# A change to a kernel

A Trainium2 kernel in Tile. Each change is traced through the code before it is run; then its result is given, and at the end why.

## The inputs

The reference program's inputs, by name, type and shape:

~~~text
x: float32 [1, 256, 512]
ctx_2048: float32 [1, 4096, 512]
L0_xattn_wq: float32 [512, 2048]
L0_xattn_wk: float32 [512, 512]
L0_xattn_wv: float32 [512, 512]
L0_xattn_wo: float32 [2048, 512]
L0_xattn_wk_ctx: float32 [512, 512]
L0_xattn_wv_ctx: float32 [512, 512]
L0_xattn_q_norm_w: float32 [128]
L0_xattn_k_norm_w: float32 [128]
L0_attn_W_in: float32 [2320, 512]
L0_attn_conv_w: float32 [1280, 4]
L0_attn_conv_b: float32 [1280]
L0_attn_dt_bias: float32 [16]
L0_attn_A_log: float32 [16]
L0_attn_D: float32 [16]
L0_attn_norm_weight: float32 [1024]
L0_attn_W_out: float32 [512, 1024]
L0_ffn_gate_w: float32 [512, 32]
L0_ffn_wg: float32 [32, 512, 192]
L0_ffn_wu: float32 [32, 512, 192]
L0_ffn_wd: float32 [32, 192, 512]
L0_ffn_sg: float32 [512, 384]
L0_ffn_su: float32 [512, 384]
L0_ffn_sd: float32 [384, 512]
~~~

## The kernel

This version passes the check below. Parts that the changes do not touch are left out, as marked.

~~~python
from contextlib import ExitStack, nullcontext
import numpy as np
import concourse.bass as bass
import concourse.tile as tile
from concourse import mybir
from concourse.ap import dram_disjoint_views
from concourse.masks import make_identity
from concourse._compat import with_exitstack
FP = mybir.dt.float32
U32 = mybir.dt.uint32
I32 = mybir.dt.int32
AF = mybir.ActivationFunctionType
ALU = mybir.AluOpType
AX = mybir.AxisListType
PSUM = bass.MemoryType.PSUM
P = 128
L = 256
NT = L // P
DM = 512
KD = DM // P
T = 4096
CK = 512
NC = T // CK
NH = 16
NKV = 4
REP = NH // NKV
HD = 128
# ... lines 28 to 33 left out
DIT = DI // P
# ... lines 35 to 55 left out
HEAD = 4
# ... lines 57 to 65 left out
def perceiver_layer(ctx: ExitStack, tc: tile.TileContext, a: dict, out: bass.AP):
    nc = tc.nc
    V, S, G, TE = nc.vector, nc.scalar, nc.gpsimd, nc.tensor
# ... lines 69 to 87 left out
    V.tensor_reduce(nb, nw, AX.X, ALU.max, apply_absolute_value=True)
# ... lines 89 to 112 left out
    def layer(ctx, bounded):
# ... lines 114 to 130 left out
        def carve(tl, *shapes):
# ... lines 132 to 134 left out
            for shape in shapes:
# ... lines 136 to 142 left out
                out.append(v)
            assert at <= tl.shape[1]
            return out
        def ring(views):
            state = [0]
            def take():
                state[0] += 1
                return views[(state[0] - 1) % len(views)]
            return take
# ... lines 152 to 169 left out
        def turn_xn(t, tp, halves=False):
            for k in range(KD):
                TE.transpose(tp[:, k * P:(k + 1) * P], xn[:, t, k * P:(k + 1) * P], ident)
            for copy, ks in (((V.tensor_copy, slice(0, KD // 2)), (S.copy, slice(KD // 2, KD))) if halves else
                             ((V.tensor_copy, slice(0, KD)),)):
                turned = copy(xT[:, ks, t * P:(t + 1) * P], tp.rearrange("p (k n) -> p k n", k=KD)[:, ks])
            return turned
        def project(ps, lhs, rhs_of):
            for k in range(KD):
                last = TE.matmul(ps, lhs(k), rhs_of(k), start=(k == 0), stop=(k == KD - 1))
            return last
# ... lines 181 to 188 left out
        ps_tp = pool("ps_tp", 1 if bounded else 2, space=PSUM)
        ps_mm = pool("ps_mm", 2, space=PSUM)
        ps_sc = pool("ps_sc", 3 if bounded else 1, space=PSUM)
# ... lines 192 to 194 left out
        def load_ctx(c):
            ct = ctxp.tile([P, CK // P, KD, P], FP, tag="ctx", name="ctx")
            with tc.issue_after(settled[0]) if c == 2 else nullcontext():
# ... lines 198 to 209 left out
        def head_squares(raw, apart=False):
            sq = (xn[:, 1, :].rearrange("p (h d) -> p h d", h=REP) if apart else
                  ps_tp.tile([P, REP, HD], FP, tag="tp", name="sq"))
# ... lines 213 to 216 left out
        def turn_heads(dst, src, by, room=(krp, "tr")):
# ... lines 218 to 232 left out
        def context_tiles(c):
# ... lines 234 to 238 left out
            def key_transpose(i):
                tp = (ps_sc if bounded else ps_tp).tile([P, NKV, P], FP, tag="sc" if bounded else "tp", name="kTp")
                raw = raws.pop(i)
                for h in range(NKV):
                    TE.transpose(tp[:, h, :], raw[:, h, :], ident)
                if bounded:
                    S.copy(kT[:, :, i * P:(i + 1) * P], tp)
                else:
                    S.activation(kT[:, :, i * P:(i + 1) * P], tp, AF.Copy, scale=kw_col)
# ... lines 248 to 257 left out
        def fast_weights(sums):
# ... lines 259 to 284 left out
            fast["quads"], fast["sets"] = ring([q0, q1]), ring(carve(ctx0, *[(4, P)] * 4))
# ... lines 286 to 296 left out
        def first_step(sums):
# ... lines 298 to 303 left out
            def bank(held=False):
                p, tag = (ps_mm, "mm") if held or not bounded else (ps_sc, "sc")
                return p.tile([P, 512], FP, tag=tag, name="ps_first")
            def product(ps, lhs, rhs, j, start=True):
                for k in range(2):
                    TE.matmul(ps, lhs[:, j, k, :], rhs[:, k, :], start=(start and k == 0), stop=(k == 1),
                              skip_group_check=True)
                return ps
# ... lines 312 to 318 left out
            def p1(j):
                x[j] = product(bank(True), a11, b11, j)
                S.copy(v[:, j, :], x[j])
            def p2(j):
                product(x[j], a12, b21, j, False)
                S.copy(flat(key(j)), x.pop(j))
            def p6(j):
                V.tensor_tensor(v[:, j, :], product(bank(), S2, T2, j), v[:, j, :], ALU.add)
            def p7(j):
                V.tensor_tensor(v[:, 2 + j, :], product(bank(), S3, b12, j), v[:, j, :], ALU.add)
            def p4(j):
                V.tensor_tensor(flat(key(2 + j)), product(bank(), a22, T4, j), v[:, 2 + j, :], ALU.add)
                return key_done(2 + j)
            def p5(j):
                z[j] = product(bank(), S1, T1, j)
                V.tensor_tensor(v[:, 2 + j, :], z[j], v[:, 2 + j, :], ALU.add)
            def p3(j):
                product(z[j], S4, b22, j, False)
# ... lines 337 to 347 left out
        three = ring([(ps_mm, "mm"), (ps_mm, "mm"), (ps_tp, "tp")] if bounded else [(ps_mm, "mm")])
        def fast_steps(c, behind=None):
# ... lines 350 to 394 left out
            def product(name, weights, first, others):
                y11, t3, y21, y22, t1, t2, t4 = fast["y", weights]
                b = {}
                def bank(n):
                    p, tag = three()
                    b[n] = p.tile([P, 512], FP, tag=tag, name="ps_kv")[:, 0:Q]
                def mm(n, i, y, start):
                    if start:
                        bank(n)
                    TE.matmul(b[n], sets[name][i], y, start=start, stop=True, skip_group_check=True)
                def p1():
                    b["q"] = v01[:, 1:4] if others is None else fast["quads"]()
                    mm("x", 0, y11, True)
                    S.copy(w, b["x"])
                def p6():
                    mm("y", 4, t2, True)
                    V.tensor_tensor(u2, b["y"], w, ALU.add)
                def p2():
                    mm("x", 1, y21, False)
                    b["to"] = first(b["x"])
                def p7():
                    mm("y", 5, t3, False)
                    V.tensor_tensor(u3, b["y"], w, ALU.add)
                def p5():
                    mm("z", 3, t1, True)
                    V.tensor_tensor(b["q"][:, 2], b["z"], u3, ALU.add)
                def p4():
                    mm("o", 2, t4, True)
                    V.tensor_tensor(b["q"][:, 1], b["o"], u3, ALU.add)
                def p3():
                    mm("z", 6, y22, False)
                    V.tensor_tensor(b["q"][:, 0], b["z"], u2, ALU.add)
                    if others is not None:
                        others(b["to"], b["q"])
                    if name in coming:
                        left(*coming[name])
                return [p1, p6, p2, p7, p5, p4, p3]
# ... lines 432 to 437 left out
            turn = lambda i: (lambda: key_transpose(i))
            P1 = product("P1", "B11", lambda x: S.copy(v01[:, 0], x), None)
            P2 = product("P2", "B21", *into_keys(0, v01))
            P6 = product("P6", "T2", *into_values((v01, v01)))
            P7 = product("P7", "T3", *into_values((v23, v01)))
            P4 = product("P4", "T4", *into_keys(2, v23))
            P5 = product("P5", "T1", *into_values((v23, v23), (v01, v01)))
            P3 = product("P3", "B22", *into_values((v01, v01)))
            spaced = lambda ps, i: ps[0:2] + [keys(i)] + ps[2:4] + [keys(i + 1)] + ps[4:]
            with tc.issue_after(behind) if behind else nullcontext():
# ... lines 448 to 450 left out
            return P1 + P2 + spaced(P6, 0) + P7 + [turn(0), turn(1)] + P4 + spaced(P5, 2) + P3 + [turn(2), turn(3)]
        tab_q, tab_k, *sums = carve(oacc, (2, NT, HD), (2, NT, HD), T, T, T)
        room = carve(lacc, *[(REP, HD)] * 8)
        take_ro, take_ru = ring([room[i] for i in (0, 1, 4, 5, 7)]), ring([room[i] for i in (2, 6, 3)])
# ... lines 455 to 461 left out
        def norm_rope(ps, t, tb):
# ... lines 463 to 468 left out
            with tc.issue_after(summed.ins):
# ... lines 470 to 472 left out
            roped.append(V.tensor_tensor(o, o, u, ALU.add).ins)
            heads_done.append(G.tensor_tensor(o, o, r.unsqueeze(2).to_broadcast([P, REP, HD]), ALU.mult).ins)
# ... lines 475 to 489 left out
        for t in range(NT):
            turned = turn_xn(t, ps_sc.tile([P, 512], FP, tag="sc", name="lnT"))
        with tc.issue_after(turned.ins):
# ... lines 493 to 497 left out
        with tc.issue_after(normed.ins):
            weight_sums(*sums)
        def self_block(t, w, tb, dst):
            ps = ps_mm.tile([P, 512], FP, tag="mm", name="ps_self")
            project(ps, lambda k: xT[:, k, t * P:(t + 1) * P], lambda k: w[:, k, :])
            o = norm_rope(ps.rearrange("p (h d) -> p h d", d=HD), t, tb)
            if bounded and w is not wq[3]:
                by_blocks.append(lambda: turn_heads(dst, o, qd.pop(), (krp, "tr") if w is wq[2] else (pp, "pr")))
                return
            def turn():
                tp = ps_tp.tile([P, REP, P], FP, tag="tp", name="selfT")
                for h in range(REP):
                    TE.transpose(tp[:, h, :], o[:, h, :], ident)
                S.copy(dst, tp)
            return turn
        def self_value(t):
            ps = ps_mm.tile([P, 512], FP, tag="mm", name="ps_v0")
# ... lines 515 to 522 left out
        def behind_head(group, n=1):
            with tc.issue_after(heads_done[-1]):
                for _ in range(n):
                    next(early[group])
        def last_first():
            with tc.issue_after(roped[-1]):
# ... lines 529 to 533 left out
        for f in (of_heads[0], *key_turns[0:1], of_heads[1], *key_turns[1:2], last_first,
# ... lines 535 to 538 left out
            turn = f()
            while len(by_blocks) > (1 if f is not q[3][1] else 0):
                by_blocks.pop(0)()
            if f not in (weights_of, one, two, last_first):
                turns.append(turn)
            while len(turns) > 3:
                turn = turns.pop(0)
                if turn:
                    turn()
        turns = [turn for turn in turns if turn]
# ... lines 549 to 561 left out
        settled.append(pin(nc.sync.dma_start(by_head, a["by_head"].partition_broadcast(P))).ins)
        next(placed)
        with tc.issue_after(heads_done[-1]):
# ... lines 565 to 572 left out
        def bounded_attention(beside):
            bq = small.tile([P, 3], FP, tag="bq", name="bq", bufs=1)
            with tc.issue_after(turned.ins):
                V.tensor_reduce(bq[:, 0:1], qw_bc, AX.X, ALU.max, apply_absolute_value=True)
                V.tensor_reduce(bq[:, 1:2], kw_bc, AX.X, ALU.max, apply_absolute_value=True)
# ... lines 578 to 581 left out
            def scores(s, g, t, n):
                kT, _, r = kv[s]
                i = keys_of(s, t)[n]
                sc = ps_sc.tile([P, REP * P], FP, tag="sc", name="scT")
                scored.append(TE.matmul(sc, kT[:, g, i * P:(i + 1) * P], qT[:, t, heads4(g), :].rearrange("p h q -> p (h q)"),
                                        start=True, stop=True).ins)
# ... lines 588 to 590 left out
                S.activation(pr, sc, AF.Exp, bias=shift, scale=SCALE if r is None else r[:, i, g:g + 1])
                if s == 0 and i == t:
                    p3 = pr.rearrange("p (h q) -> p h q", q=P)
                    with tc.issue_after(masked[-1]) if masked else nullcontext():
                        masked.append(V.tensor_tensor(p3, p3, upper.unsqueeze(1).to_broadcast([P, REP, P]), ALU.mult).ins)
                if s == 0:
                    if n < t:
                        first_pr.append(pr)
# ... lines 599 to 603 left out
            def values(s, g, t, n, pr):
                _, v, _ = kv[s]
                keys = keys_of(s, t)
                i, last = keys[n], n == len(keys) - 1
                if n == 0:
                    outs[g, t] = ps_o.tile([P, REP * P], FP, tag="o", name="oT")
                TE.matmul(outs[g, t], v[:, i, g * HD:(g + 1) * HD], pr, start=(n == 0), stop=last)
                if last:
# ... lines 612 to 616 left out
                    if s == NC:
                        ps = ps_sc.tile([P, REP * P], FP, tag="sc", name="ps_l")
# ... lines 619 to 623 left out
            for s in range(NC + 1):
# ... lines 625 to 636 left out
                for n, st in enumerate(steps):
                    if s == 0 and n == 3:
                        for turn in turns:
                            turn()
                    pending.append((*st, scores(*st)))
# ... lines 642 to 644 left out
                    if len(pending) > 2:
                        with tc.issue_after(scored[-1]) if s == 0 or (s == NC and n < 4) else nullcontext():
                            values(*pending.pop(0))
                    if s < NC:
                        while done < min(len(extra), len(extra) * (n + 1) // (len(steps) - 4)):
                            with tc.issue_after(scored[-1]) if s == 1 else nullcontext():
# ... lines 651 to 657 left out
        def general_attention():
            with ExitStack() as gctx:
                stp = gctx.enter_context(tc.tile_pool(name="gstp", bufs=2))
                ps_s2 = gctx.enter_context(tc.tile_pool(name="ps_s2", bufs=1, space=PSUM))
# ... lines 662 to 666 left out
                take_pr, take_pt = ring(room[0:2]), ring(room[2:5])
# ... lines 668 to 670 left out
                for turn in turns:
                    turn()
                for s in range(NC + 1):
# ... lines 674 to 682 left out
                    for t in range(NT):
                        nk = len(keys_of(s, t))
                        width = nk * P
                        for hp in range(NH // 2):
# ... lines 687 to 689 left out
                            sc = ps_s2.tile([P, 2, CK], FP, tag="sc2", name="sc")
                            for j in range(2):
                                TE.matmul(sc[:, j, :width], qT[:, t, hp * 2 + j, :], kT[:, g, :width],
                                          start=True, stop=True)
                            if s == 0:
                                V.tensor_tensor(sc[:, :, width - P:width], sc[:, :, width - P:width],
                                                cmask.unsqueeze(1).to_broadcast([P, 2, P]), ALU.add)
                                V.tensor_reduce(st["m"][:, cols], sc[:, :, :width], AX.X, ALU.max)
                            else:
                                mx = small.tile([P, 2], FP, tag="mx", name="mx")
                                V.tensor_reduce(mx, sc[:, :, :width], AX.X, ALU.max)
# ... lines 701 to 703 left out
                            for j in range(2):
                                S.activation(pr[:, j, :width], sc[:, j, :width], AF.Exp,
                                             bias=st["neg"][:, i0 + j:i0 + j + 1], scale=SCALE,
                                             accum_out=st["sum"][:, i0 + j:i0 + j + 1])
                            if s > 0:
                                d = small.tile([P, 2], FP, tag="d", name="d")
                                V.tensor_tensor(d, stats[s - 1]["m"][:, cols], st["m"][:, cols], ALU.subtract)
                                S.activation(st["corr"][:, cols], d, AF.Exp, scale=SCALE)
                            pts = []
                            for j in range(2):
                                tp = ps_tp.tile([P, CK // P, P], FP, tag="tp", name="pT")
                                for i in range(nk):
                                    TE.transpose(tp[:, i, :], pr[:, j, i * P:(i + 1) * P], ident)
                                pt = take_pt()
                                (V.tensor_copy if j == 0 else S.copy)(pt[:, :nk, :], tp[:, :nk, :])
                                pts.append(pt)
                            pv = ps_mm.tile([P, 2, HD], FP, tag="mm", name="pv")
# ... lines 721 to 740 left out
                for t in range(NT):
                    for hq in range(NH // 4):
# ... lines 743 to 745 left out
                        tp = ps_tp.tile([P, 4, P], FP, tag="tp", name="aTp")
                        for h in range(4):
                            TE.transpose(tp[:, h, :], o_sb[:, t, hq * 4 + h, :], ident)
                        S.copy(aT[:, t, hq * 4:hq * 4 + 4, :], tp)
        ps_o = pool("ps_oT", 2, space=PSUM) if bounded else None
        m = {}
        banks = ring([(ps_mm, "mm")])
        def bank(name):
            p, tag = banks()
            return p.tile([P, 512], FP, tag=tag, name=name)
        def mamba_memory():
# ... lines 757 to 762 left out
            m["off"] = ring([o.rearrange("p h d -> p (h d)") for o in off])
# ... lines 764 to 779 left out
            S.activation(m["ea", 0], a_log, AF.Exp)
# ... lines 781 to 793 left out
        def steps_of(t):
            vdt, nab, u, z, z2, ser, dt, dA, acs = (m[n, t] for n in ("vdt", "nab", "u", "z", "z2", "ser", "dt", "dA", "acs"))
            def product():
                turn_xn(t, bank("lnT"), halves=True)
                ps = bank("ps_dt")
                project(ps[:, 0:SH], lambda k: xT[:, k, tok(t)], lambda k: m["w_bcd"][:, k, 256:272])
                V.tensor_tensor(vdt, ps[:, 0:SH], dt_bias, ALU.add)
                V.tensor_scalar(nab, vdt, -1.0, None, ALU.mult)
                V.tensor_tensor(nab, nab, vdt, ALU.min)
                S.activation(u, nab, AF.Exp)
# ... lines 804 to 815 left out
            def sums():
# ... lines 817 to 821 left out
                if t == 0:
                    V.tensor_tensor(m["decay", 0], ps[:, SH:2 * SH], acs, ALU.subtract)
                    S.activation(m["decay", 0], m["decay", 0], AF.Exp)
            return product, series, sums
        decay_begun = []
        def decays(t):
# ... lines 828 to 838 left out
            def piece(q):
                for hh in range(q * 4, q * 4 + 4):
                    begun = V.tensor_scalar(lm[:, hh, :], lm[:, hh, :], acs[:, hh:hh + 1], 0.0, ALU.subtract, ALU.min)
                    if hh == 0:
                        decay_begun.append(begun)
                with tc.issue_after(gated[-1]) if gated else nullcontext():
                    S.activation(lm[:, q * 4:q * 4 + 4, :], lm[:, q * 4:q * 4 + 4, :], AF.Exp)
                    if t > 0 and q == 3:
                        S.activation(m["e1"], m["e1"], AF.Exp)
# ... lines 848 to 872 left out
        def gates(t):
            def piece(j):
# ... lines 875 to 877 left out
                gated.append(S.activation(m["zs"][:, t, j * 512:(j + 1) * 512], ps, AF.Silu).ins)
            return [lambda j=j: piece(j) for j in range(2)]
        def tokens_back(t):
            xc, xdt = m["xc", t], m["xdt"][:, t, :]
            def piece(q):
                tp = bank("xtT")
                for i in range(4):
                    TE.transpose(tp[:, i * P:(i + 1) * P], xc[:, q * 4 + i, :], ident)
                cols = slice(q * 512, (q + 1) * 512)
                V.tensor_tensor(heads(xdt[:, cols]), heads(tp),
# ... lines 888 to 900 left out
                m["py", t, j] = py = ps_o.tile([P, REP * P], FP, tag="o", name="ps_yd")
# ... lines 902 to 905 left out
        def turn_b():
            tp = bank("b0T")[:, 0:P]
            b0 = m["b0"] = m["off"]()[:, 0:P]
            TE.transpose(tp, m["xc", 0][:, XCT - 2, :], ident)
            V.tensor_copy(b0, tp)
# ... lines 911 to 922 left out
                for i in range(4):
                    TE.matmul(po[:, tok(i)], m["s0"][:, tok(4 * j + i)], m["xc", t][:, XCT - 1, :], start=True, stop=True)
                m["off", t, j] = off = m["off"]()
                V.tensor_tensor(off, po, m["e1"][:, 4 * j:4 * j + 4, :].rearrange("p c l -> p (c l)"), ALU.mult)
            return [lambda j=j: piece(j) for j in range(2)]
        def assemble(t):
            y, yT, zs = m["y", t], m["yT", t], m["zs"][:, t, :]
            flat = lambda ap: ap.rearrange("p c l -> p (c l)")
            sq = m["xdt"][:, t, :]
            for j in range(2):
                cs = slice(4 * j, 4 * j + 4)
                G.tensor_tensor(y[:, cs, :], m["xc", t][:, cs, :], d_col[:, cs].unsqueeze(2).to_broadcast([P, 4, P]), ALU.mult)
                if t > 0:
                    G.tensor_tensor(flat(y[:, cs, :]), flat(y[:, cs, :]), m["off", t, j], ALU.add)
            for j in range(2):
                cs, cols = slice(4 * j, 4 * j + 4), slice(j * 512, (j + 1) * 512)
                V.tensor_tensor(flat(y[:, cs, :]), m["py", t, j], flat(y[:, cs, :]), ALU.add)
                V.tensor_tensor(flat(y[:, cs, :]), flat(y[:, cs, :]), zs[:, cols], ALU.mult)
                S.activation(sq[:, cols], flat(y[:, cs, :]), AF.Square)
                V.tensor_tensor(yT[:, cs, :], y[:, cs, :], norm_w[:, cs].unsqueeze(2).to_broadcast([P, 4, P]), ALU.mult)
            for n in (512, 256, 128):
                (G if t > 0 else V).tensor_tensor(sq[:, 0:n], sq[:, 0:n], sq[:, n:2 * n], ALU.add)
        def mamba_out(t, between=lambda: None):
            ps, ss = bank("ps_out"), bank("ps_ss")[:, 0:SH]
            for k in range(DIT):
                last = TE.matmul(ps, m["yT", t][:, k, :], w_out[k // 4][:, k % 4, :], start=(k == 0), stop=(k == DIT - 1)).ins
                if k == 3:
                    between()
                if k == DIT - 3:
                    with tc.issue_after(last):
                        TE.matmul(ss, m["xdt"][:, t, 0:P], ones[:, 0:SH], start=True, stop=True)
            ry = small.tile([P, 1], FP, tag="ry", name="ry")
            power_half(ry, ss[:, 0:1], 1.0 / DI, 1e-5, 1)
            V.scalar_tensor_tensor(x_sb[:, t, :], ps, ry, x_sb[:, t, :], ALU.mult, ALU.add)
            return layernorm(t)
        def routing_memory():
            r = carve(lacc[:, 1], (P,), (P,), (NE,), (NT, NE), (NT, NE), (NT, NE), (NT, NE), (NT, NE), (NT, 8), (NT, 8),
                      (NT, TOPK), (NT, TOPK), (NT,), (NT * TOPK, NE), (FT, L), (1,), (1,), (1,), (1,), (NE,), (NE,), (NE,), (1,), (1,))
            names = ("iota", "before", "first", "gate", "ev", "mask", "rank", "dst", "m8", "idx", "rowf", "w8", "den", "hot", "act",
                     "p", "free", "key", "pos", "keys", "at", "less", "behind", "back")
            m.update(zip(names, r))
            m["hot"] = m["hot"].rearrange("p (t k) e -> p t k e", t=NT)
            G.iota(m["iota"], pattern=[[1, P]], base=0, channel_multiplier=0, allow_small_or_imprecise_dtypes=True)
            V.tensor_scalar(m["first"], m["iota"][:, 0:NE], float(P), None, ALU.mult)
            G.iota(m["p"], pattern=[[0, 1]], base=0, channel_multiplier=1, allow_small_or_imprecise_dtypes=True)
# ... lines 968 to 973 stand in the diff
            sc, ev = m["gate"][:, t, :], m["ev"][:, t, :]
            V.tensor_scalar(sc, pg, 0.0, None, ALU.min)
# ... lines 976 to 982 stand in the diff
            V.max(m["m8"][:, t, :], sc)
            V.max_index(i8[:, t, :], m["m8"][:, t, :], sc)
# ... lines 985 to 991 stand in the diff
                    out=xg_rows[t * TOPK + k], in_=xn[:, t, :], in_offset=None,
                    out_offset=bass.IndirectOffsetOnAxis(ap=row[:, t, k:k + 1], axis=0))
        def ranks(t):
            mask = m["mask"]
            pr = bank("ps_rank")[:, 0:NE]
            for u in range(t):
                TE.matmul(pr, ones, mask[:, u, :], start=(u == 0), stop=False)
            TE.matmul(pr, m["before"], mask[:, t, :], start=(t == 0), stop=True)
            V.tensor_copy(m["rank"][:, t, :], pr)
        def places():
            mask, first, pos, key, keys, at, less = (m[n] for n in ("mask", "first", "pos", "key", "keys", "at", "less"))
            few, n, low = slice(0, NE), NE - FIXED, slice(FIXED, NE)
            keyed = member[:, 0, 0:n]
            pc = bank("ps_count")
            for t in range(NT):
                TE.matmul(pc[:, 0:NE], ones, mask[:, t, :], start=(t == 0), stop=(t == NT - 1))
            pp = bank("ps_count2")
            for t in range(NT):
                TE.matmul(pp[few, 0:16], mask[:, t, :], ones[:, 0:16], start=(t == 0), stop=(t == NT - 1))
            V.scalar_tensor_tensor(keys, pc[:, 0:NE], float(NE), m["iota"][:, 0:NE], ALU.mult, ALU.subtract)
            V.tensor_scalar(keys, keys, float(2 * NE), None, ALU.add)
            V.scalar_tensor_tensor(key[few], pp[few, 0:1], float(NE), m["p"][few], ALU.mult, ALU.subtract)
            V.scalar_tensor_tensor(key[few], key[few], float(2 * NE), m["free"][few], ALU.add, ALU.mult)
            V.tensor_scalar(at[few, 0:n], keys[few, low], key[few], None, ALU.is_gt)
            V.tensor_reduce(pos[few], at[few, 0:n], AX.X, ALU.add)
            last, behind = n - 4, m["behind"]
            V.tensor_scalar(behind[few], pos[few], float(last), m["back"][few], ALU.is_ge, ALU.mult)
            V.tensor_scalar(key[few], pos[few], float(last - TAIL), 4.0, ALU.is_ge, ALU.mult)
            V.scalar_tensor_tensor(pos[few], pos[few], key[few], behind[few], ALU.add, ALU.add)
            V.tensor_scalar(at[few], ident[few, few], pos[few], None, ALU.mult)
            V.tensor_scalar(less[few, 0:n], m["iota"][few, 0:n], pos[few], None, ALU.is_equal)
            ps = bank("ps_place")
            TE.matmul(ps[:, 0:NE], ones[few], at[few], start=True, stop=True)
            TE.matmul(ps[:, NE:NE + n], number[few], less[few, 0:n], start=True, stop=True)
            V.tensor_copy(at, ps[:, 0:NE])
            V.tensor_copy(expert, ps[:, NE:NE + n])
            wide = float(WIDE - FIXED)
            V.tensor_scalar(first[:, low], at[:, low], float(P), float(FIXED * P), ALU.mult, ALU.add)
            V.tensor_scalar(less[:, low], at[:, low], wide, 0.0, ALU.subtract, ALU.max)
            V.scalar_tensor_tensor(first[:, low], less[:, low], -float(HALFP), first[:, low], ALU.mult, ALU.add)
            V.tensor_scalar(less[:, low], at[:, low], float(SMALL - FIXED), 0.0, ALU.subtract, ALU.max)
            V.scalar_tensor_tensor(first[:, low], less[:, low], -float(QUARTER), first[:, low], ALU.mult, ALU.add)
            V.memset(less[:, 0:FIXED], 0.0)
            V.tensor_scalar(less[:, low], at[:, low], wide, float(HALFP), ALU.is_ge, ALU.mult)
            for c0, more in ((SMALL - FIXED, QUARTER), (n - TAIL, -QUARTER)):
                V.tensor_scalar(keyed, at[:, low], float(c0), float(more), ALU.is_ge, ALU.mult)
                V.tensor_tensor(less[:, low], less[:, low], keyed, ALU.add)
        def rows_of(t):
            V.tensor_scalar(m["dst"][:, t], m["iota"][:, 0:NE], float(L), None, ALU.mult)
            V.tensor_tensor(m["dst"][:, t], m["dst"][:, t], m["rank"][:, t], ALU.add)
            V.tensor_tensor(own[:, 0:TOPK], m["hot"][:, t], m["dst"][:, t].unsqueeze(1).to_broadcast([P, TOPK, NE]), ALU.mult)
            V.tensor_reduce(m["rowf"][:, t, :], own[:, 0:TOPK], AX.X, ALU.add)
            V.tensor_copy(row[:, t, :], m["rowf"][:, t, :])
        def result_rows():
            rank, dst = m["rank"], m["dst"]
            by_tile = lambda ap: ap.unsqueeze(1).to_broadcast([P, NT, NE])
            V.tensor_tensor(dst, rank, by_tile(m["less"]), ALU.add)
            V.tensor_scalar(dst, dst, float(P), float(NOROOM), ALU.is_ge, ALU.mult)
            V.tensor_tensor(dst, dst, rank, ALU.add)
            V.tensor_tensor(dst, dst, by_tile(m["first"]), ALU.add)
            for t in range(NT):
                V.tensor_tensor(own[:, 0:TOPK], m["hot"][:, t], dst[:, t].unsqueeze(1).to_broadcast([P, TOPK, NE]), ALU.mult)
                V.tensor_reduce(m["rowf"][:, t, :], own[:, 0:TOPK], AX.X, ALU.add)
            V.tensor_scalar(m["m8"][:, :, 0:TOPK], m["rowf"], float(ZROW), None, ALU.min)
            V.tensor_copy(row_y, m["m8"][:, :, 0:TOPK])
        def place_rows():
            n, w, q = NE - FIXED, WIDE - FIXED, SMALL - FIXED
            p, half = m["p"], lambda i: slice(i * HALFP, (i + 1) * HALFP)
            def pairs(to, experts, per):
                e2 = experts.rearrange("p (n i) -> p i n", i=2)
                for i in range(2):
                    V.tensor_scalar(to[half(i)], e2[half(i), i], float(per), p[half(i)], ALU.mult, ALU.add)
                V.tensor_scalar(to[half(1)], to[half(1)], -float(HALFP), None, ALU.add)
            for to, experts, per in ((place_f[:, 0:n], expert, P), (place_f[:, n + n // 2:n + n // 2 + w], expert[:, 0:w], L)):
                V.tensor_scalar(to, experts, float(per), p, ALU.mult, ALU.add)
            pairs(place_f[:, n:n + n // 2], expert, REST)
            pairs(place_f[:, n + n // 2 + w:], expert[:, w:], L)
            c = n + n // 2 + w + (q - w) // 2
            for i in range(4):
                rows = slice(i * QUARTER, (i + 1) * QUARTER)
                V.tensor_scalar(place_f[rows, c:c + 1], expert[rows, q + i:q + i + 1], float(L), -float(i * QUARTER),
                                ALU.mult, ALU.add)
            V.tensor_tensor(place_f[:, c:c + 1], place_f[:, c:c + 1], p, ALU.add)
            V.tensor_copy(place, place_f)
        def picks(t):
            for e in range(HEAD):
                V.tensor_scalar(pick[:, t, e, :], m["iota"], m["rank"][:, t, e:e + 1], m["mask"][:, t, e:e + 1],
                                ALU.is_equal, ALU.mult)
        def shares():
            V.tensor_scalar(m["keys"], m["keys"], -2.0 * NE, None, ALU.add)
            V.tensor_tensor(m["keys"], m["keys"], m["iota"][:, 0:NE], ALU.add)
            V.tensor_scalar(m["keys"], m["keys"], 1.0 / NE, None, ALU.mult)
            V.tensor_tensor(m["keys"], m["keys"], m["less"], ALU.add)
            V.tensor_reduce(m["key"], m["keys"], AX.X, ALU.max)
            V.tensor_scalar(crowded, m["key"][0:1], float(P), None, ALU.is_gt)
            V.tensor_reduce(m["den"], m["m8"][:, :, 0:TOPK], AX.X, ALU.add)
            V.tensor_scalar(m["den"], m["den"], 1e-20, None, ALU.add)
            V.reciprocal(m["den"], m["den"])
            V.tensor_tensor(m["w8"], m["m8"][:, :, 0:TOPK], m["den"].unsqueeze(2).to_broadcast([P, NT, TOPK]), ALU.mult)
        def shared_hidden(t):
# ... lines 1092 to 1110 stand in the diff
                TE.matmul(ps, m["act"][:, j, tok(t)], sd[:, j, :], start=(j == 0), stop=(j == FT - 1))
            V.tensor_tensor(x_sb[:, t, :], ps, x_sb[:, t, :], ALU.add)
        held, rests, weights = [], [], {}
        def rows_at(out, src, c):
            G.indirect_dma_start(out=out, out_offset=None, in_=src,
                                 in_offset=bass.IndirectOffsetOnAxis(ap=place[:, c:c + 1], axis=0))
        def wait_for(dma, behind):
            if behind is not None:
                tc.add_manual_dep(dma.ins, behind.ins.name, mybir.DependencyInfo(
                    mybir.DependencyClass.Sync, mybir.DependencyReason.DATA), reason="transfers in order")
        def load_weights(to, n, fixed, behind=None):
            if fixed:
                for i in range(2):
                    wait_for(nc.sync.dma_start(to[i], a["experts"][2 * n + i]), behind)
                nc.sync.dma_start(to[2], a["down_rest"][2 * n:2 * n + 2].rearrange("e p n -> (e p) n"))
            else:
                s = 2 * n - FIXED
                for i in range(2):
                    rows_at(to[i], a["experts"].rearrange("e p n -> (e p) n"), s + i)
                rows_at(to[2], a["down_rest"].rearrange("e p n -> (e p) n"), NE - FIXED + s // 2)
        def load_pair(n, behind=None):
            if n < NP:
                k = n % NHELD
                weights[n] = (held[2 * k], held[2 * k + 1], rests[k])
                load_weights(weights[n], n, 2 * n < FIXED, behind)
        def hold(*tiles, behind=None):
            for tl in tiles:
                held.append(carve(tl, (WEX,))[0])
                if len(held) % 2 == 0 and len(held) <= FIXED:
                    load_pair(len(held) // 2 - 1, behind)
        run = lambda fs: [f() for f in fs]
        order = [XCT - 2, XCT - 1] + list(range(XCT - 2))
        def first_tile():
            mamba_memory()
            product, series, sums = steps_of(0)
            piece = channels(0)[0]
            piece = [piece[c] for c in order]
            lm = decays(0)
            yield from ([f] for f in project_out(0))
            yield from ([], [], [product])
            yield from ([series] + piece[0:2], piece[2:4], piece[4:6] + [sums, lm[0]], piece[6:8], piece[8:10], lm[1:3], lm[3:5])
        plan = first_tile()
        beside = lambda: next(plan, [])
        if bounded:
            bounded_attention(beside)
            banks = ring([(ps_mm, "mm"), (ps_sc, "sc"), (ps_mm, "mm"), (ps_sc, "sc"), (ps_tp, "tp"), (ps_sc, "sc")])
        else:
            general_attention()
            ps_o = pool("ps_oT", 2, space=PSUM)
        for fs in plan:
            run(fs)
        out1 = project_out(1)
        product, series, sums = steps_of(1)
        chans, silu = zip(*(channels(t) for t in range(NT)))
        out1[0]()
        silu[0]()
        out1[1]()
        run(tokens_back(0))
        turn_b()
        out1[2]()
        mixing(0)()
        out1[3]()
        w_z = [wpiece(a["W_inT"][:, c0:c0 + 512], f"w_in{c0}") for c0 in (0, 512)]
        w_out = [wpiece(a["W_outT"][j * 512:(j + 1) * 512, :], f"w_out{j}") for j in range(2)]
        sgu, = carve(oacc, (KD, 2, FSH))
        nc.sync.dma_start(sgu, a["sgu"].rearrange("(k p) b n -> p k b n", p=P))
        sd, gw = carve(kv[NC][0], (FT, DM), (KD, NE))
        nc.sync.dma_start(sd, a["sd"].rearrange("(j p) n -> p j n", p=P))
        S.dma_start(gw, a["gate_w"].rearrange("(k p) e -> p k e", p=P))
        rests.extend(carve(kv[NC][1], *[(DM,)] * 4) + carve(oacc, (KD * 2 * FSH,), (DM,), (DM,))[1:])
        run(within(0))
        state()
        routing_memory()
        xg_rows = dram_disjoint_views(xg, NT * TOPK)
        product()
        series()
        lm = decays(1)
        run(chans[1][c] for c in order[0:3])
        sums()
        lm[0]()
        run(chans[1][c] for c in order[3:])
        run(gates(0))
        run(lm[1:])
        hold(*w_x, lacc[:, 0], behind=decay_begun[-1])
        assemble(0)
        silu[1]()
        run(tokens_back(1))
        mixing(1)()
        run(gates(1))
        hold(*w_z)
        run(carried(1))
        run(within(1))
        mamba_out(0)
        assemble(1)
        n = NE - FIXED
        pick, number, expert, place_f, member, own, members = carve(
            m["kv", 1], (NT * HEAD, P), (P,), (n,), (NPL,), (TAIL, NE), (TAIL, NE), (4 * TAIL,))
        pick = pick.rearrange("p (t e) r -> p t e r", t=NT)
        turn_latents = lambda t: turn_xn(t, bank("lnT"), halves=True)
        normed = mamba_out(1, lambda: turn_latents(0))
        hold(wvc, wkc, ctx0)
        hold(*w_out)
# ... lines 1213 to 1239 stand in the diff
        for k in range(KD):
            ps = bank("ps_pick")
            for t in range(NT):
                TE.matmul(ps, xn[:, t, k * P:(k + 1) * P], pick[:, t].rearrange("p e r -> p (e r)"),
                          start=(t == 0), stop=(t == NT - 1))
            S.copy(picked[:, k], ps.rearrange("p (e r) -> p e r", r=P))
        hold(oacc.rearrange("p t g n -> p (t g n)")[:, 0:WEX], kv[NC][0])
        for n in range(FIXED // 2, NHELD):
            load_pair(n)
        actx.close()
        def gather(src, rows, t, rings):
            got = []
            for k, (pool, tag) in enumerate(rings):
                yk = pool.tile([P, DM], FP, tag=tag, name="yk")
                G.indirect_dma_start(out=yk, out_offset=None, in_=src,
                                     in_offset=bass.IndirectOffsetOnAxis(ap=rows[:, t, k:k + 1], axis=0))
                got.append(yk)
            return got
        def add(got, t, ks=range(TOPK)):
            for k in ks:
                yk = got[k]
                V.scalar_tensor_tensor(x_sb[:, t, :], yk, m["w8"][:, t, k:k + 1], x_sb[:, t, :], ALU.mult, ALU.add)
        class Rounds:
            def __init__(self, ctx, weights):
                pool = lambda name, bufs, **kw: ctx.enter_context(tc.tile_pool(name=name, bufs=bufs, **kw))
                self.weights = weights
                self.e2, self.e4 = pool("e2", 2), pool("e4", 4)
                self.ps_x, self.ps_gu = pool("ps_x", 2, space=PSUM), pool("ps_gu", 2, space=PSUM)
                self.ps_t, self.ps_ye = pool("ps_t", 1, space=PSUM), pool("ps_ye", 3, space=PSUM)
                zeroed = pool("zeroed", 1)
                self.zeroed = [zeroed.tile([P, 2 * P], FP, tag=f"z{i}", name="hid") for i in range(2)]
                self.zeroed4 = zeroed.tile([P, 3 * P], FP, tag="z4", name="hid4")
                for z in (*self.zeroed, self.zeroed4):
                    G.memset(z, 0.0)
                self.rows, self.xgT, self.hid, self.hidT, self.y, self.done, self.last = {}, {}, {}, {}, {}, {}, {}
            def row0(self, n):
                return 2 * n * P if 2 * n < WIDE else WIDE * P + (2 * n - WIDE) * HALFP
            def blocks(self, n):
                return 2 if 2 * n < WIDE else 1
            def fetch(self, n, r0=None):
                if r0 is None and 2 * n < FIXED:
                    r0 = [(2 * n + i) * L for i in range(2)]
                for i in range(self.blocks(n) if r0 is None else 2):
                    to = self.rows[n, i] = self.e4.tile([P, DM], FP, tag="xg", name="xg_sb")
                    if r0 is not None:
# ... lines 1285 to 1288 left out
            def turn(self, n, blocks=None):
                for i in range(blocks or self.blocks(n)):
                    tp = self.ps_x.tile([P, KD, P], FP, tag="x", name="xgTp")
                    src = self.rows.pop((n, i))
                    for k in range(KD):
                        TE.transpose(tp[:, k, :], src[:, k * P:(k + 1) * P], ident)
                    self.xgT[n, i] = self.e4.tile([P, KD, P], FP, tag="xgT", name="xgT")
                    V.tensor_copy(self.xgT[n, i], tp)
# ... lines 1297 to 1301 left out
            def gate_up_halves(self, n):
# ... lines 1303 to 1312 left out
                for i in range(2):
                    h = self.half(i)
                    self.done[n] = V.tensor_tensor(hid[h, P + i * REST:P + (i + 1) * REST], si[h, P:FE], ps[h, FE + P:], ALU.mult).ins
            def turn_hidden_halves(self, n):
                tp = self.ps_t.tile([P, 2, P], FP, tag="t", name="hidTp")
                h = self.hid.pop(n)
                for j in range(2):
                    TE.transpose(tp[:, j, :], h[:, j * P:(j + 1) * P], ident)
                self.hidT[n] = self.e2.tile([P, 2, P], FP, tag="hidT", name="hidT")
                for js in [slice(0, 1), slice(1, 2)] if n == NP - 1 else [slice(0, 2)]:
                    S.copy(self.hidT[n][:, js], tp[:, js])
# ... lines 1324 to 1331 left out
            def gate_up_quarters(self, n):
# ... lines 1333 to 1343 left out
                for i in range(4):
                    q = self.quarter(i)
                    self.done[n] = V.tensor_tensor(hid[q, P + i * REST:P + (i + 1) * REST], si[q, P:FE], ps[q, FE + P:],
                                                   ALU.mult).ins
# ... lines 1348 to 1366 left out
            def spread(self, n, by, total, first, last, tiles=range(NT)):
                for t in tiles:
                    TE.matmul(total[t], by[:, t * P:(t + 1) * P], self.y[n], start=first, stop=last)
            def gate_up(self, n):
                hid = self.hid[n] = self.e2.tile([P, 2 * FE], FP, tag="hid", name="hid")
                for i in range(2):
# ... lines 1373 to 1375 left out
                    self.last[n] = project(ps, lambda k: xT[:, k, :], lambda k: w[:, k, :]).ins
# ... lines 1377 to 1380 left out
                    self.done[n] = V.tensor_tensor(hid[:, c0:c0 + REST], si[:, P:FE], ps[:, FE + P:], ALU.mult).ins
            def turn_hidden(self, n):
                tp = self.ps_t.tile([P, 3, P], FP, tag="t", name="hidTp")
                h = self.hid.pop(n)
                for j in range(3):
                    TE.transpose(tp[:, j, :], h[:, j * P:(j + 1) * P], ident)
                self.hidT[n] = self.e2.tile([P, 3, P], FP, tag="hidT", name="hidT")
                S.copy(self.hidT[n], tp)
# ... lines 1389 to 1402 left out
        with ExitStack() as rctx:
# ... lines 1404 to 1407 left out
            idx, rowf, sc, rank, mask, iota = (m[n] for n in ("idx", "rowf", "gate", "rank", "mask", "iota"))
            result_rows()
            spread, = carve(m["kv", 0], (TAIL // 2, L))
            def weights_back():
                V.tensor_tensor(sc, sc, mask, ALU.mult)
                V.tensor_tensor(sc, sc, m["den"].unsqueeze(2).to_broadcast([P, NT, NE]), ALU.mult)
                free = NE - FIXED
                V.tensor_tensor(member, m["at"].unsqueeze(1).to_broadcast([P, TAIL, NE]),
                                iota[:, free - TAIL:free].unsqueeze(2).to_broadcast([P, TAIL, NE]), ALU.is_equal)
                of, of_all = {}, carve(members, *[(TAIL,)] * 4)
                for t in range(NT):
                    for name, v in (("rank", rank), ("sc", sc)):
                        V.tensor_tensor(own, member, v[:, t].unsqueeze(1).to_broadcast([P, TAIL, NE]), ALU.mult)
                        of[name, t] = of_all[len(of)]
                        V.tensor_reduce(of[name, t], own, AX.X, ALU.add)
                for t in range(NT):
                    for u0 in range(0, TAIL // 2, HEAD):
                        us = range(u0, min(u0 + HEAD, TAIL // 2))
                        tp = main.ps_x.tile([P, HEAD, P], FP, tag="x", name="spreadT")
                        for u in us:
                            w = pick[:, t, u - u0, :]
                            for i in range(2):
                                s = 2 * u + i
                                V.tensor_scalar(w[:, i * HALFP:(i + 1) * HALFP], iota[:, 0:HALFP], of["rank", t][:, s:s + 1],
                                                of["sc", t][:, s:s + 1], ALU.is_equal, ALU.mult)
                            TE.transpose(tp[:, u - u0, :], w, ident)
                        V.tensor_copy(spread[:, u0:us[-1] + 1, t * P:(t + 1) * P], tp[:, 0:len(us)])
# ... lines 1435 to 1443 left out
            def add_behind(n, k0, k1):
                with tc.issue_after(main.done[n]):
                    for k in range(k0, k1):
                        add(got[k // TOPK], k // TOPK, [k % TOPK])
            for u, n in enumerate(units):
# ... lines 1449 to 1454 left out
                if FIRST < n + 1 and coming:
                    main.turn(coming[0])
                if 0 < n <= LAST:
                    down(before)
                    if n + 1 == FIRST:
                        with tc.issue_after(main.last[n]):
                            main.turn(n + 1)
                elif n > LAST:
                    main.down_here(before)
                if n == LAST:
                    got.append(gather(ye, row_y, 0, r_k * TOPK))
                elif n == LAST + 1:
                    total = [main.ps_ye.tile([P, DM], FP, tag="ye", name="total") for _ in range(NT)]
                    got.append(gather(ye, row_y, 1, r_k * 4 + r_x * 2))
# ... lines 1469 to 1490 left out
            with arms.Else():
# ... lines 1492 to 1494 left out
                for n in range(NP):
                    main.weights[n] = (held[2 * (n % 2)], held[2 * (n % 2) + 1], rests[n % 2])
                    load_weights(main.weights[n], n, True)
                    for h in range(NT):
                        r0 = [(2 * n + i) * L + h * P for i in range(2)]
                        main.fetch(n, r0)
                        main.turn(n, 2)
# ... lines 1502 to 1559 left out
~~~

## The check

Each version is built for the chip and then run in the instruction-level simulator with its race detector on. The run must end, and the outputs must be finite and agree with the reference within bounds. A version can fail by a data race, a semaphore race, a deadlock, NaN or inf, wrong values, a read of memory that it has not written, or a refusal by the build. The simulator fills memory that was never written with NaN and refuses most reads of bytes that still belong to an earlier tile. Tile gives a tile its slot at its first write; tiles of one tag take their slots in the order in which the code first writes them, while other ready work may be reordered; a deadlock over slots is found when the kernel is built.

## Change 1, to the kernel above

~~~diff
--- before.py
+++ after.py
@@ -968,6 +968,7 @@
             V.tensor_scalar(m["free"], m["p"], float(FIXED), None, ALU.is_ge)
             V.tensor_scalar(m["back"], m["free"], -float(TAIL + 4), None, ALU.mult)
             V.tensor_tensor(m["before"], upper, ident, ALU.subtract)
+        routed = []
         def route(t):
             pg = bank("ps_gate")[:, 0:NE]
             project(pg, lambda k: xT[:, k, tok(t)], lambda k: gw[:, k, :])
@@ -976,7 +977,7 @@
             V.tensor_scalar(ev, pg, 0.0, -1.0, ALU.max, ALU.mult)
             V.tensor_tensor(ev, ev, sc, ALU.add)
             S.activation(sc, sc, AF.Exp)
-            S.activation(ev, ev, AF.Exp)
+            exps = S.activation(ev, ev, AF.Exp)
             V.tensor_scalar(ev, ev, 1.0, None, ALU.add)
             V.reciprocal(ev, ev)
             V.tensor_tensor(sc, sc, ev, ALU.mult)
@@ -985,7 +986,8 @@
             V.tensor_copy(m["idx"][:, t, :], i8[:, t, :])
             V.tensor_tensor(m["hot"][:, t], m["iota"][:, 0:NE].unsqueeze(1).to_broadcast([P, TOPK, NE]),
                             m["idx"][:, t, 0:TOPK].unsqueeze(2).to_broadcast([P, TOPK, NE]), ALU.is_equal)
-            V.tensor_reduce(m["mask"][:, t, :], m["hot"][:, t].rearrange("p k e -> p e k"), AX.X, ALU.add)
+            mask = V.tensor_reduce(m["mask"][:, t, :], m["hot"][:, t].rearrange("p k e -> p e k"), AX.X, ALU.add)
+            routed.append((exps.ins, mask.ins))
         def scatter(t, ks=range(TOPK)):
             for k in ks:
                 G.indirect_dma_start(
@@ -1092,19 +1094,21 @@
             def product(b):
                 ps = m["sh_ps", t, b] = bank("ps_sgu")[:, 0:FSH]
                 last = project(ps, lambda k: xT[:, k, tok(t)], lambda k: sgu[:, k, b, :])
+                return tc.issue_after(last.ins)
+            def gate():
                 h = m["sh"][:, 0:FSH]
-                if b == 1:
+                with tc.issue_after(routed[-1][0]):
                     S.activation(h, m["sh_ps", t, 0], AF.Silu)
+                with tc.issue_after(routed[-1][1]):
                     for c in (slice(0, P), slice(P, FSH)):
-                        V.tensor_tensor(h[:, c], h[:, c], ps[:, c], ALU.mult)
-                return tc.issue_after(last.ins)
+                        V.tensor_tensor(h[:, c], h[:, c], m["sh_ps", t, 1][:, c], ALU.mult)
             def turn():
                 tp = bank("ps_sh")[:, 0:FSH].rearrange("p (j n) -> p j n", n=P)
                 for j in range(FT):
                     TE.transpose(tp[:, j, :], m["sh"][:, j * P:(j + 1) * P], ident)
                 for js in (slice(0, 1), slice(1, FT)):
                     S.copy(m["act"][:, js, tok(t)], tp[:, js])
-            return product, turn
+            return product, gate, turn
         def shared_down(t):
             ps = bank("ps_shared") if t == 0 else ps_o.tile([P, REP * P], FP, tag="o", name="ps_shared")
             for j in range(FT):
@@ -1213,27 +1217,30 @@
         picked, = carve(m["kv", 0], (KD, HEAD, P))
         G.iota(number, pattern=[[0, P]], base=0, channel_multiplier=1, allow_small_or_imprecise_dtypes=True)
         route(0)
-        product, turn0 = shared_hidden(0)
+        product, gate0, turn0 = shared_hidden(0)
         with product(0):
             turn_latents(1)
-        route(1)
         product(1)
         ranks(0)
         rows_of(0)
         with tc.issue_after(normed.ins):
             scatter(0)
-        product, turn1 = shared_hidden(1)
-        with product(0):
+        route(1)
+        gate0()
+        product, gate1, turn1 = shared_hidden(1)
+        product(0)
+        with product(1):
             turn0()
-            ranks(1)
+        ranks(1)
         rows_of(1)
         scatter(1)
-        product(1)
         shared_down(0)
+        gate1()
         places()
         place_rows()
-        for t in range(NT):
-            picks(t)
+        with tc.issue_after(routed[-1][1]):
+            for t in range(NT):
+                picks(t)
         shares()
         turn1()
         shared_down(1)
~~~

### Trace

1. The diff, hunk by hunk.
 - `routed = []`: a new Python list, with no memory behind it.
 - `route`: the second Exp is named `exps` (ScalarE).
 - `route`: the mask reduce is named `mask` (VectorE), and the pair is appended as `.ins`. No operand changes.
 - `shared_hidden`: Silu and the two multiplies leave `product(1)` for a new `gate()`, under `issue_after(routed[-1][0])` and `issue_after(routed[-1][1])`. They touch `m["sh"]` and the PSUM tiles `m["sh_ps", t, 0]` and `m["sh_ps", t, 1]`.
 - Main sequence: `route(1)` moves behind `scatter(0)`, `gate0()` follows it, both products of t=1 come before `turn0`, `ranks(1)` leaves the block, `gate1()` follows `shared_down(0)`, and `picks` gets an issue edge. The order of `bank()` tiles changes.

2. Names and operands. `gate()` reads `m["sh_ps", t, 1]`. For t=0, `product(1)` has run before `gate0()`. For t=1, both products have run before `gate1()`. `h` is defined inside `gate()`. Each multiply has one PSUM input and one SBUF input on VectorE, which fits the one-PSUM-input limit the Trainium skill gives in "PSUM — Partial Sum Buffer". The bare `product(0)` and `product(1)` calls discard a context that is never entered, so no edge comes from them. `routed[-1]` at `gate0()` is the entry of `route(1)`, already appended.

3. Routing data. `ranks(0)` needs only `mask[:, 0]`, from `route(0)`. `ranks(1)` reads masks 0 and 1 and is traced after `route(1)`. `rows_of(1)` reads `rank[:, 1]`, and `scatter(1)` follows it. `xT` columns of t=1 are written by `turn_latents(1)`, ahead of `route(1)` and the t=1 products. These closures hold by traced dependencies.

4. PSUM slots when `bounded` is true. The ring is mm, sc, mm, sc, tp, sc, with 2, 3 and 1 slots, so tile n has a slot at the latest once tile n-6 and all before it are released. Number the tiles:
 - 3 gate(0), 4 sgu(0,0), 5 lnT(1), 6 sgu(0,1), 7 rank(0), 8 gate(1)
 - 9 sgu(1,0), 10 sgu(1,1), 11 sh(0), 12 rank(1), 13 shared(0)
 - 14 count, 15 count2, 16 place, 17 sh(1)

 Tile 10 needs tile 4, whose reader is the Silu of `gate0`. That Silu is after the Exp of `route(1)`, whose `ev` is computed from tile 8, and tile 8 needs only tile 2. There is no loop.
 Tile 12 needs tile 6, read by the multiply after `route(1)`'s mask, also free of tile 12.
 Tile 15 needs tile 9, 11 or 13, and tile 9 is read by `gate1`'s Silu. That Silu overwrites `m["sh"]` after `turn0`'s transposes, and those write tile 11, which needs tile 5 or 7. Tile 16 needs tile 10 or 12, and tile 10 is read by `gate1`'s multiply. The bounded order is satisfiable.

5. Does the other variant get the same ring? `banks = ring([(ps_mm, "mm")])` is set before the branch. Only `if bounded:` reassigns it to the six-entry ring. The else arm prints `general_attention()` and `ps_o = pool("ps_oT", 2, space=PSUM)`, and leaves `banks` alone. `ps_mm = pool("ps_mm", 2, space=PSUM)` has two slots. So with `bounded` false every `bank()` tile of the tail shares two slots of tag "mm". The call sites of `layer` are left out. The parameter and the kernel's own `nb` maximum point to a run-time choice between two built bodies.

6. The old order under two slots, as a test of that reading. For t=0, sgu(0,0) was held while lnT(1) and then gate(1) used the second slot in turn, and sgu(0,1) then took it. Silu and the multiplies came directly, releasing both. For t=1, sgu(1,0) was held while sh(0) and rank(1) used the other slot, then shared with sgu(1,1). Never more than two were held. `mamba_out` fits likewise: `ps_out` is held while lnT and then ss pass through the other slot. The old tail fits two slots exactly.

7. The new order for t=0 under two slots. Slot A: sgu(0,0), held until `gate0`'s Silu. Slot B: lnT(1), released by its copies, then sgu(0,1), held until `gate0`'s multiplies. The next tile of the tag is `ps_rank` in `ranks(0)`, and it needs A or B. Can Silu run early, as ready work, and free A? Its block is `with tc.issue_after(routed[-1][0]):`, an edge to `exps` of `route(1)`. That Exp reads `ev`, computed from `pg`, the `ps_gate` tile of `route(1)`. That tile is first written after `ps_rank`, since tiles of one tag take slots in code order. The chain is: rank(0) waits for A or B; A waits for Silu; Silu waits for Exp(1); Exp(1) waits for gate(1)'s tile; that tile stands behind rank(0). Slot B is no way out, because its multiplies also need `h` from the same Silu. This closes a cycle with no schedule around it.

8. Even were the ranks tile out of the way, gate(1)'s own tile would need A or B and its Exp would gate their release, so the loop stands without relying on `ranks(0)`.

9. The new order for t=1, apart from the issue edges. `product(0)` and `product(1)` take both slots with sgu(1,0) and sgu(1,1). `turn0` then needs a slot for `ps_sh`. Those two are released only by `gate1`, whose Silu writes `m["sh"]`, the same buffer `turn0`'s transposes must read first (`TE.transpose(tp[:, j, :], m["sh"]...`). The transposes cannot write without a slot, so this is a second cycle, made of data dependencies alone.

10. Remaining places. The issue edge on `picks` points to an earlier VectorE instruction that its mask operand already depends on. `shared_down(0)` reads `m["act"]` for t=0 from `turn0`, traced before it. `places` in the bounded body was covered in step 4. No race or unwritten read shows there.

11. Weighing. The bounded body looks sound. The general body, with two "mm" slots for all of `bank()`, holds both sgu tiles across `ranks(0)` and `route(1)` while Silu is tied behind `route(1)`'s Exp. The forecast is a slot deadlock found when the kernel is built, before any value is computed. The remaining doubt is the unseen call of `layer` with `bounded` false.

Verdict before the run: it deadlocks (chance of passing: 5 in 100).

### Result

The version deadlocked.

~~~text
DeadlockException: Deadlock detected!
Tile ps_rank_15891 (needed by I-15892, InstMatmult from kernel.py::1001) is waiting for a slot of tag 'mm' of pool 'ps_mm' (bufs=2); all of that tag's slots are held by ps_sgu_15874, ps_sgu_15886.
If the tiles on a line above must be live at the same time, raise bufs= for their tag or give some of them another tag.
  line 1563, in kernel: with tile.TileContext(nc) as tc:
~~~

## Trying a fix

Step 7 found it: `ps_rank_15891` waits for tag 'mm' of `ps_mm` (bufs=2), whose slots `ps_sgu_15874` and `ps_sgu_15886` hold until `gate0`, behind `route(1)`'s Exp. Step 9 names a second cycle at `ps_sh`. The general body's tail needs more slots; `ps_sc` and `ps_tp` have them.

~~~diff
--- before.py
+++ after.py
@@ -1217,4 +1217,6 @@
         picked, = carve(m["kv", 0], (KD, HEAD, P))
         G.iota(number, pattern=[[0, P]], base=0, channel_multiplier=1, allow_small_or_imprecise_dtypes=True)
+        if not bounded:
+            banks = ring([(ps_mm, "mm"), (ps_sc, "sc"), (ps_mm, "mm"), (ps_tp, "tp"), (ps_tp, "tp")])
         route(0)
         product, gate0, turn0 = shared_hidden(0)
~~~

Counted from gate(0), the general tail gets mm, sc, mm, tp, tp. rank(0) takes tp, gate(1) finds mm freed by gate(0), sgu(1,0) takes sc after `gate0`'s Silu, and sh(0) takes rank(0)'s tp slot. `ps_count` takes sc after `gate1`'s Silu. Both cycles open with no added PSUM. The bounded ring is untouched. The doubt is left-out lines, or a race that the deadlock hid. Chance of passing: 85 in 100.

The patched version passed the check.

The run confirms that with five slots for the tail of the general body every tile finds one and the outputs pass, though no printed line shows which of the two bodies the simulated run took; the patched version was not run on a chip. The patch cures the fault: `ps_rank` and `ps_sh` no longer wait on tiles whose release waits for them. No line of the change is given up; the tail now also occupies the slots of `ps_sc` and `ps_tp`. The run does not test separately that step 9's cycle alone would have deadlocked.

## Why change 1 failed

The deciding rule is the one the check states: tiles of one tag take their slots in code order, at first write. A reader of a held tile may therefore wait for work that needs a later tile of that tag only while there are slots enough for that one and every earlier tile still held at its first write. Before the change, Silu and the multiplies came directly behind the second product, with no issue edge to `route(1)`, and `turn0` came before the second product of t=1, so two slots were enough.

On a chip. The build stops while the instructions are being ordered, so no program exists and nothing reaches a chip.

The trace in hindsight. The forecast was right. Step 7 decided it, on the two-slot ring that step 5 established for the general arm. One side remark in step 10 is false for t=0: `picks(0)` reads `mask[:, 0]`, which comes from `route(0)`, while the issue edge points to the mask reduce of `route(1)`, so for t=0 the edge is a new one. It points to an earlier VectorE instruction and plays no part in the deadlock.

The doubt in step 11, whether `layer` is built with `bounded` false, rested on a left-out call. The message settles it in substance: the six-entry ring of the bounded arm has no two neighbouring "mm" entries, so it could not give "mm" both to `ps_rank` and to the `ps_sgu` tile taken just before it.

Step 9's second cycle was not reached by the message. The patched version does not have it: `ps_sh` takes a slot of `ps_tp`, while the two products of t=1 are held in `ps_sc` and `ps_mm`.

To carry over. When a change delays the readers of PSUM tiles behind a later step, list the tiles held at each new first write of the tag, for every arm that builds the code with its own ring. An issue edge to, or a data dependency on, work that needs a later tile of that tag can close a cycle once the slots run out.
